# A change to a kernel

A Trainium2 kernel in Tile. Each change is traced through the code before it is run; then its result is given, and at the end why.

## The inputs

From the reference program:

~~~python
kernel_name = 'mk_xattn_ffn_d2_seqx_r8_1f17cd'
~~~

The reference program's inputs, by name, type and shape:

~~~text
x: float32 [8, 128, 512]
ctx_4096: float32 [8, 128, 512]
mask_1x1xSxS2_ff0: float32 [1, 1, 128, 128]
L0_xattn_Wq: float32 [512, 512]
L0_xattn_bq: float32 [512]
L0_xattn_Wk: float32 [512, 512]
L0_xattn_bk: float32 [512]
L0_ffn_W: float32 [512, 512]
L0_ffn_b: float32 [512]
L0_ffn_A: float32 [64, 512]
L0_ffn_B: float32 [512, 64]
L0_ffn_gate_w: float32 [4, 512]
L0_ffn_gate_b: float32 [4]
L1_xattn_q_proj_w: float32 [4096, 512]
L1_xattn_k_proj_w: float32 [1024, 512]
L1_xattn_v_proj_w: float32 [1024, 512]
L1_xattn_o_proj_w: float32 [512, 4096]
L1_xattn_q_norm_w: float32 [128]
L1_xattn_k_norm_w: float32 [128]
L1_ffn_gate_w: int32 [512, 1792]
L1_ffn_gate_z: int32 [4, 1792]
L1_ffn_gate_s: float32 [4, 1792]
L1_ffn_up_w: int32 [512, 1792]
L1_ffn_up_z: int32 [4, 1792]
L1_ffn_up_s: float32 [4, 1792]
L1_ffn_down_w: int32 [1792, 512]
L1_ffn_down_z: int32 [14, 512]
L1_ffn_down_s: float32 [14, 512]
~~~

## The kernel

This version passes the check below.

~~~python
import math
from contextlib import ExitStack, nullcontext
import concourse.bass as bass
import concourse.tile as tile
from concourse import mybir
from concourse.masks import make_identity
from concourse._compat import with_exitstack
F32 = mybir.dt.float32
F32R = mybir.dt.float32r
I32 = mybir.dt.int32
AF = mybir.ActivationFunctionType
ALU = mybir.AluOpType
AX = mybir.AxisListType
PSUM = bass.MemoryType.PSUM
P = 128
D = 512
KT = D // P
NB = 8
HB = 4
TOK = HB * P
NG = 8
NREP = 4
HD = 128
SQ = 32
NQ = P // SQ
IC = 1792
NI = IC // P
LN_EPS = 1e-5
RMS_EPS = 1e-5
def f32(ap):
    return ap.bitcast(F32)
@with_exitstack
def tile_layers(ctx: ExitStack, tc: tile.TileContext, t, out: bass.AP):
    nc = tc.nc
    def pool(stack, name, bufs, space=None, side="left"):
        kw = {"side": side}
        if space is not None:
            kw["space"] = space
        return stack.enter_context(tc.tile_pool(name=name, bufs=bufs, reuse_waits="tile", **kw))
    const = pool(ctx, "const", 1)
    stage = pool(ctx, "stage", 3)
    small = pool(ctx, "small", 3)
    big = pool(ctx, "big", 2)
    dram = ctx.enter_context(tc.tile_pool(name="dram", bufs=1, space=bass.MemoryType.DRAM))
    ident = const.tile([P, P], F32, name="ident")
    make_identity(nc, ident)
    nhalf = const.tile([P, 16], F32, name="nhalf")
    nc.vector.memset(nhalf, -0.5)
    def split_pool(h, lo, src):
        nc.gpsimd.tensor_scalar(h, src, 1.0, 1.0, ALU.mult, ALU.mult)
        nc.gpsimd.tensor_tensor(lo, src, f32(h), ALU.subtract)
    def split_fast(h, lo, src):
        nc.scalar.copy(h, src)
        nc.vector.tensor_tensor(lo, src, f32(h), ALU.subtract)
    def load_split(dram_ap, h, lo, split, n=D):
        s = stage.tile([P, D], F32, name="wstage")
        nc.sync.dma_start(s[:, :n], dram_ap)
        split(h, lo, s[:, :n])
    def mm3(o, ah, al, bh, bl, start, stop):
        nc.tensor.matmul(o, ah, bl, start=start, stop=False)
        nc.tensor.matmul(o, ah, bh, start=False, stop=False)
        nc.tensor.matmul(o, al, bh, start=False, stop=stop)
    def layernorm_stats(x):
        st = small.tile([P, 6], F32, name="bnst")
        nc.vector.bn_stats(st, x)
        mv = small.tile([P, 2], F32, name="mv")
        nc.vector.bn_aggr(mv, st)
        rstd = small.tile([P, 1], F32, name="rstd")
        nc.gpsimd.tensor_scalar(rstd, mv[:, 1:2], 1.0, LN_EPS, ALU.mult, ALU.add)
        nc.gpsimd.tensor_tensor(rstd, rstd, nhalf[:, 0:1], ALU.pow)
        return mv, rstd
    def layernorm_x(x, stats=None):
        mv, rstd = stats or layernorm_stats(x)
        xn = stage.tile([P, D], F32, name="xn", bufs=2)
        nc.vector.tensor_scalar(xn, x, mv[:, 0:1], rstd, ALU.subtract, ALU.mult)
        return xn
    def layernorm_t(xn, nh, nl, cols, ps_tr, extra=None, tag="tr"):
        tp = ps_tr.tile([P, KT, P], F32, name=tag)
        for k in range(KT):
            nc.tensor.transpose(tp[:, k, :], xn[:, k * P : (k + 1) * P], ident)
        nc.scalar.copy(nh[:, :, cols], tp)
        nc.vector.tensor_tensor(nl[:, :, cols], tp, f32(nh[:, :, cols]), ALU.subtract)
        if extra is not None:
            nc.scalar.copy(extra[:, :, cols], tp)
    def layernorm_T(hf, ps_tr, extra=None):
        nh = big.tile([P, KT, TOK], F32R, name="xnT_h")
        nl = big.tile([P, KT, TOK], F32R, name="xnT_l")
        for b in range(HB):
            layernorm_t(layernorm_x(xs[hf][:, b, :]), nh, nl, slice(b * P, (b + 1) * P), ps_tr, extra)
        return nh, nl
    xs = [const.tile([P, HB, D], F32, name=f"xs{hf}") for hf in range(2)]
    NE = 5
    LAG = 3
    skv = ctx.enter_context(ExitStack())
    cpool = pool(skv, "cpool", 1, side="right")
    kvp = pool(skv, "kvp", 2, side="right")
    s0 = ctx.enter_context(ExitStack())
    w0 = pool(s0, "w0", 1)
    l0 = pool(s0, "l0", 1)
    cTh = [cpool.tile([P, KT, TOK], F32R, name=f"cT_h{hf}") for hf in range(2)]
    cTl = [cpool.tile([P, KT, TOK], F32R, name=f"cT_l{hf}") for hf in range(2)]
    def load_ctxT(hf, split):
        for k in range(KT):
            load_split(
                t["ctxT"][k * P : (k + 1) * P, hf * TOK : (hf + 1) * TOK],
                cTh[hf][:, k, :], cTl[hf][:, k, :], split,
            )
    ps_kv = pool(skv, "ps_kv", 3, PSUM, "right")
    sln = skv.enter_context(ExitStack())
    ps_tr = pool(sln, "ps_tr", 2, PSUM, "right")
    ps_s = pool(s0, "ps_s", 1, PSUM)
    ps_mm = pool(s0, "ps_mm", 2, PSUM)
    wts = {}
    def tile_w0(nm):
        wts[nm] = tuple(
            w0.tile([P, KT, D], F32R, name=("wq0_" if nm == "WqT" else "wkf0_") + p) for p in "hl"
        )
    tile_w0("WqT")
    tile_w0("WkT")
    def load_w0(nm, split):
        h, lo = wts[nm]
        for k in range(KT):
            load_split(t[nm][k * P : (k + 1) * P, :], h[:, k, :], lo[:, k, :], split)
    bq_sb = w0.tile([P, KT], F32, name="bq_sb")
    bk_sb = w0.tile([P, KT], F32, name="bk_sb")
    b0 = w0.tile([P, D], F32, name="b0")
    gb = w0.tile([P, 4], F32, name="gb")
    ag = w0.tile([P, KT, P], F32, name="ag")
    bTh, bTl = (w0.tile([P, D], F32R, name=f"bT_{p}") for p in "hl")
    nc.vector.memset(ag[:, :, 68:128], 0.0)
    scale0 = 1.0 / math.sqrt(D)
    def proj_T(w, src, bias, dst):
        for j in range(KT):
            ps = ps_mm.tile([P, TOK], F32, name="mm")
            cols = slice(j * P, (j + 1) * P)
            for k in range(KT):
                mm3(
                    ps, w[0][:, k, cols], w[1][:, k, cols], src[0][:, k, :], src[1][:, k, :],
                    k == 0, k == KT - 1,
                )
            nc.scalar.activation(dst[:, j, :], ps, AF.Identity, bias=bias[:, j : j + 1])
    def layer0(hf):
        xt = xs[hf]
        xn = layernorm_T(hf, ps_tr)
        kT = l0.tile([P, KT, TOK], F32, name="k0T", bufs=2)
        proj_T(wts["WkT"], (cTh[hf], cTl[hf]), bk_sb, kT)
        yield
        qT = l0.tile([P, KT, TOK], F32, name="qx", bufs=2)
        proj_T(wts["WqT"], xn, bq_sb, qT)
        yield
        sp = ps_s.tile([P, HB, P], F32, name="s")
        for b in range(HB):
            cols = slice(b * P, (b + 1) * P)
            for j in range(KT):
                nc.tensor.matmul(
                    sp[:, b, :], qT[:, j, cols], kT[:, j, cols], start=(j == 0), stop=(j == KT - 1)
                )
        nm = small.tile([P, HB], F32, name="nm")
        nc.vector.tensor_reduce(nm, sp, AX.X, ALU.max, negate=True)
        nms = l0.tile([P, HB], F32, name="nms")
        nc.vector.tensor_scalar(nms, nm, scale0, None, ALU.mult)
        pr = l0.tile([P, HB, P], F32, name="p0")
        sm = small.tile([P, HB], F32, name="sm")
        for b in range(HB):
            nc.scalar.activation(
                pr[:, b, :], sp[:, b, :], AF.Exp, bias=nms[:, b : b + 1], scale=scale0,
                accum_out=sm[:, b : b + 1],
            )
        rs = small.tile([P, HB], F32, name="rs")
        nc.vector.reciprocal(rs, sm)
        yield
        tp = ps_tr.tile([P, HB, P], F32, name="tr")
        for b in range(HB):
            nc.tensor.transpose(tp[:, b, :], pr[:, b, :], ident)
        pTh = l0.tile([P, HB, P], F32R, name="p0T")
        pTl = l0.tile([P, HB, P], F32, name="p0").bitcast(F32R)
        nc.scalar.copy(pTh, tp)
        nc.vector.tensor_tensor(pTl, tp, f32(pTh), ALU.subtract)
        for b in range(HB):
            ch, cl = (l0.tile([P, D], F32R, name=f"cn_{p}", bufs=1) for p in "hl")
            load_split(t["ctx"][hf * HB + b], ch, cl, split_pool)
            ps = ps_mm.tile([P, D], F32, name="mm")
            mm3(ps, pTh[:, b, :], pTl[:, b, :], ch, cl, True, True)
            nc.vector.scalar_tensor_tensor(
                xt[:, b, :], ps, rs[:, b : b + 1], xt[:, b, :], ALU.mult, ALU.add
            )
        yield
        xf = l0.tile([P, KT, TOK], F32, name="qx", bufs=2)
        nh, nl = layernorm_T(hf, ps_tr, xf)
        for b in range(HB):
            nc.gpsimd.tensor_tensor(xt[:, b, :], xt[:, b, :], b0, ALU.add)
        yield
        agp = ps_s.tile([P, HB, P], F32, name="s")
        for b in range(HB):
            cols = slice(b * P, (b + 1) * P)
            for k in range(KT):
                nc.tensor.matmul(
                    agp[:, b, :], xf[:, k, cols], ag[:, k, :], start=(k == 0), stop=(k == KT - 1)
                )
        gs = l0.tile([P, HB, 4], F32, name="gs")
        nc.vector.tensor_tensor(
            gs, agp[:, :, 64:68], gb.unsqueeze(1).to_broadcast([P, HB, 4]), ALU.add
        )
        gm = l0.tile([P, HB], F32, name="gm")
        nc.vector.tensor_reduce(gm, gs, AX.X, ALU.max)
        ge = l0.tile([P, HB, 4], F32, name="ge")
        nc.vector.tensor_tensor(ge, gs, gm.unsqueeze(2).to_broadcast([P, HB, 4]), ALU.subtract)
        nc.scalar.activation(ge, ge, AF.Exp)
        gsum = l0.tile([P, HB], F32, name="gsum")
        nc.vector.tensor_reduce(gsum, ge, AX.X, ALU.add)
        nc.vector.reciprocal(gsum, gsum)
        nc.vector.tensor_tensor(ge, ge, gsum.unsqueeze(2).to_broadcast([P, HB, 4]), ALU.mult)
        top = l0.tile([P, HB], F32, name="top")
        nc.vector.tensor_reduce(top, ge, AX.X, ALU.max)
        rtop = l0.tile([P, HB], F32, name="rtop")
        nc.vector.reciprocal(rtop, top)
        fac = l0.tile([P, HB, 4], F32, name="fac")
        nc.vector.tensor_tensor(fac[:, :, 0], top, rtop, ALU.mult)
        hi = l0.tile([P, HB, 4], F32, name="ghi")
        lo_ = l0.tile([P, HB, 4], F32, name="glo")
        nc.vector.tensor_copy(hi[:, :, 3], gs[:, :, 3])
        nc.vector.tensor_tensor(hi[:, :, 2], gs[:, :, 2], gs[:, :, 3], ALU.max)
        nc.vector.tensor_tensor(hi[:, :, 1], gs[:, :, 1], hi[:, :, 2], ALU.max)
        nc.vector.tensor_copy(lo_[:, :, 1], gs[:, :, 0])
        nc.vector.tensor_tensor(lo_[:, :, 2], gs[:, :, 1], lo_[:, :, 1], ALU.max)
        nc.vector.tensor_tensor(lo_[:, :, 3], gs[:, :, 2], lo_[:, :, 2], ALU.max)
        nc.vector.tensor_tensor(fac[:, :, 1:4], hi[:, :, 1:4], lo_[:, :, 1:4], ALU.is_gt)
        nc.vector.tensor_tensor(
            fac[:, :, 1:4], fac[:, :, 1:4], fac[:, :, 0:1].to_broadcast([P, HB, 3]), ALU.mult
        )
        hm = l0.tile([P, HB, P], F32, name="p0")
        for j, (a, z) in enumerate(((0, 8), (8, 16), (16, 32), (32, 64))):
            nc.vector.tensor_tensor(
                hm[:, :, 64 + a : 64 + z], agp[:, :, a:z], fac[:, :, j : j + 1].to_broadcast([P, HB, z - a]),
                ALU.mult,
            )
        nc.scalar.copy(hm[:, :, 0:64].bitcast(F32R), hm[:, :, 64:128])
        nc.vector.tensor_tensor(
            hm[:, :, 64:128].bitcast(F32R), hm[:, :, 64:128], hm[:, :, 0:64], ALU.subtract
        )
        yield
        tp = ps_tr.tile([P, HB, P], F32, name="tr")
        for b in range(HB):
            nc.tensor.transpose(tp[:, b, :], hm[:, b, :], ident)
        hmT = l0.tile([P, HB, P], F32R, name="p0T")
        nc.scalar.copy(hmT, tp)
        wh, wl = wts["WT"]
        for b in range(HB):
            cols = slice(b * P, (b + 1) * P)
            ps = ps_mm.tile([P, D], F32, name="mm")
            for k in range(KT):
                mm3(ps, nh[:, k, cols], nl[:, k, cols], wh[:, k, :], wl[:, k, :], k == 0, False)
            nc.tensor.matmul(ps, hmT[:, b, :], bTl, start=False, stop=False)
            nc.tensor.matmul(ps, hmT[:, b, :], bTh, start=False, stop=True)
            nc.vector.tensor_tensor(xt[:, b, :], ps, xt[:, b, :], ALU.add)
    wk_st, cT_st = (l0.tile([P, KT, TOK], F32, name="qx", bufs=2) for _ in range(2))
    wq_st = l0.tile([P, KT, TOK], F32, name="k0T", bufs=2)
    for k in range(KT):
        rows = slice(k * P, (k + 1) * P)
        nc.sync.dma_start(cT_st[:, k, :], t["ctxT"][rows, 0:TOK])
        nc.sync.dma_start(wk_st[:, k, :], t["WkT"][rows, :])
    for b in range(HB):
        nc.sync.dma_start(xs[0][:, b, :], t["x"][b])
    nc.sync.dma_start(bk_sb, t["bk"])
    nc.sync.dma_start(bq_sb, t["bq"])
    for k in range(KT):
        nc.sync.dma_start(wq_st[:, k, :], t["WqT"][k * P : (k + 1) * P, :])
    h, lo = wts["WkT"]
    for k in range(KT):
        split_fast(cTh[0][:, k, :], cTl[0][:, k, :], cT_st[:, k, :])
        split_fast(h[:, k, :], lo[:, k, :], wk_st[:, k, :])
    h, lo = wts["WqT"]
    for k in range(KT):
        (split_pool if k > 1 else split_fast)(h[:, k, :], lo[:, k, :], wq_st[:, k, :])
    A, B = layer0(0), layer0(1)
    next(A)
    load_ctxT(1, split_pool)
    for b in range(HB):
        nc.sync.dma_start(xs[1][:, b, :], t["x"][HB + b])
    nc.sync.dma_start(b0, t["ffn_b"].to_broadcast([P, D]))
    nc.sync.dma_start(gb, t["gate_b"].to_broadcast([P, 4]))
    nc.sync.dma_start(ag[:, :, 0:64], t["AT"].rearrange("(k p) r -> p k r", p=P))
    nc.sync.dma_start(ag[:, :, 64:68], t["gwT"].rearrange("(k p) r -> p k r", p=P))
    bs = stage.tile([P, D], F32, name="wstage")
    nc.sync.dma_start(bs[0:64, :], t["BT"])
    nc.sync.dma_start(bs[64:128, :], t["BT"])
    split_pool(bTh, bTl, bs)
    next(B)
    next(A)
    tile_w0("WT")
    load_w0("WT", split_pool)
    next(B)
    done = False
    order = [A, B]
    while order:
        for it in list(order):
            try:
                next(it)
            except StopIteration:
                order.remove(it)
    def rms_factor(ssq, n, kind):
        ms = small.tile([P, 4], F32, name="ms" + kind)
        nc.gpsimd.tensor_scalar(ms[:, :n], ssq, 1.0 / HD, RMS_EPS, ALU.mult, ALU.add)
        r = small.tile([P, 4], F32, name="rr" + kind)
        nc.gpsimd.tensor_tensor(r[:, :n], ms[:, :n], nhalf[:, :n], ALU.pow)
        return r
    wqn = const.tile([P, HD], F32, name="wqn")
    wkn = const.tile([P, HD], F32, name="wkn")
    nc.sync.dma_start(wqn, t["qnw"].to_broadcast([P, HD]))
    nc.sync.dma_start(wkn, t["knw"].to_broadcast([P, HD]))
    nc.vector.scalar_tensor_tensor(wkn, wkn, 1.0 / math.sqrt(HD), wqn, ALU.mult, ALU.mult)
    kT_d, v_d = {}, {}
    for g in range(NG):
        for hf in range(2):
            kT_d[g, hf] = dram.tile([P, NQ, HB * SQ], F32, name=f"kT_d{g}_{hf}")
            v_d[g, hf] = dram.tile([2, P, HB * HD], F32, name=f"v_d{g}_{hf}")
    kvw, kvo = {}, {}
    def kv_load(g):
        wst = kvw[g] = kvp.tile([P, KT, 2 * HD], F32, name="wkv", bufs=1)
        nc.sync.dma_start(wst, t["kvT"][g].rearrange("(k p) n -> p k n", p=P))
    def kv_cut(g):
        wst = kvw[g]
        wh, wl = kvw[g] = tuple(kvp.tile([P, KT, 2 * HD], F32R, name=f"wkv_{p}") for p in "hl")
        for k in range(KT):
            split_fast(wh[:, k, :], wl[:, k, :], wst[:, k, :])
    def kv_part(g, hf, b0_):
        wh, wl = kvw[g]
        if b0_ == 0:
            kvo[g, hf] = (
                kvp.tile([P, HB, HD], F32, name="kn", bufs=1),
                kvp.tile([P, HB, HD], F32R, name="vh"),
                kvp.tile([P, HB, HD], F32R, name="vl"),
            )
        kn, vh, vl = kvo[g, hf]
        ps = ps_kv.tile([P, 2, 2 * HD], F32, name="kv")
        for i in range(2):
            cols = slice((b0_ + i) * P, (b0_ + i + 1) * P)
            for k in range(KT):
                mm3(
                    ps[:, i, :], cTh[hf][:, k, cols], cTl[hf][:, k, cols], wh[:, k, :], wl[:, k, :],
                    k == 0, k == KT - 1,
                )
        ssq = small.tile([P, 2], F32, name="kssq")
        for i in range(2):
            junk = small.tile([P, HD], F32, name="junk", bufs=2)
            nc.scalar.activation(junk, ps[:, i, 0:HD], AF.Square, accum_out=ssq[:, i : i + 1])
        bs = slice(b0_, b0_ + 2)
        nc.scalar.copy(vh[:, bs, :], ps[:, :, HD:])
        nc.vector.tensor_tensor(vl[:, bs, :], ps[:, :, HD:], f32(vh[:, bs, :]), ALU.subtract)
        rk = rms_factor(ssq, 2, "k")
        for i in range(2):
            nc.vector.scalar_tensor_tensor(
                kn[:, b0_ + i, :], ps[:, i, 0:HD], rk[:, i : i + 1], wkn, ALU.mult, ALU.mult
            )
    def kv_out(g, hf):
        kn, vh, vl = kvo.pop((g, hf))
        nc.sync.dma_start(v_d[g, hf][0], f32(vh).rearrange("p b d -> p (b d)"))
        nc.sync.dma_start(v_d[g, hf][1], f32(vl).rearrange("p b d -> p (b d)"))
        kb = kvp.tile([P, NQ, HB, SQ], F32, name="kT", bufs=1)
        nc.vector.transpose(
            kb.rearrange("p j b a -> p b j a"), kn.rearrange("p b (j c) -> p b j c", c=SQ)
        )
        nc.sync.dma_start(kT_d[g, hf], kb.rearrange("p j b a -> p j (b a)"))
    def kv_group(g):
        kv_load(g)
        kv_cut(g)
        for hf in range(2):
            for b0_ in (0, 2):
                kv_part(g, hf, b0_)
            kv_out(g, hf)
    for g in range(4):
        kv_group(g)
    s0.close()
    sg_sb = const.tile([P, NI, KT], F32, name="sg_sb")
    su_sb = const.tile([P, NI, KT], F32, name="su_sb")
    sd_sb = const.tile([P, KT, NI], F32, name="sd_sb")
    l1s = ctx.enter_context(ExitStack())
    pst = pool(l1s, "pst", 5)
    pk = pool(l1s, "pk", 2)
    wk = pool(l1s, "wk", 2)
    pwq = pool(l1s, "pwq", 7)
    pv = pool(l1s, "pv", 2)
    ppr = pool(l1s, "ppr", 2)
    mask_sb = wk.tile([P, NQ, P], F32, name="mask_sb", bufs=1)
    MS = ("gate", "up", "down")
    zc = wk.tile([P, len(MS), NI, D // SQ], F32, name="zc", bufs=1)
    ps_q = pool(l1s, "ps_q", 2, PSUM)
    blocks = [(g, hf) for g in range(NG - 2) for hf in range(2)]
    blocks += [(NG - 2, 0), (NG - 1, 0), (NG - 1, 1), (NG - 2, 1)]
    wsets, wset = [], []
    for j, (g, hf) in enumerate(blocks):
        if j == 0 or blocks[j - 1][0] != g:
            wsets.append((g, HB * j))
        wset.append(len(wsets) - 1)
    NU = NG * NB
    xn1 = []
    wq, wo, kTt, vht, vlt = ({} for _ in range(5))
    qps, qss, rqs, qbs, pbs, q_d, p_d, qTs, sps, nms, sms, prs, tps, pTs, avs, aTs, pos = ({} for _ in range(17))
    staged = {}
    def load_dma(kind, v, k):
        g = wsets[v][0]
        w = staged[kind, v, k] = pst.tile([P, D], F32, name="wst")
        if kind == "q":
            src = t["qpT"][k * P : (k + 1) * P, g * D : (g + 1) * D]
        else:
            src = t["opT"][(g * NREP + k) * HD : (g * NREP + k + 1) * HD, :]
        nc.sync.dma_start(w, src)
    def wo_tiles():
        return tuple(pwo.tile([P, D], F32R, name=f"wo_{p}") for p in "hl")
    def load_cut(kind, v, k):
        h, lo = wo_tiles() if kind == "o" else (pwq.tile([P, D], F32R, name=f"wq_{p}") for p in "hl")
        src = staged.pop((kind, v, k))
        nc.scalar.copy(h, src)
        (nc.gpsimd if v else nc.vector).tensor_tensor(lo, src, f32(h), ALU.subtract)
        (wq if kind == "q" else wo)[v, k] = (h, lo)
    def k_load(g, hf):
        kTt[g, hf] = pk.tile([P, NQ, HB, SQ], F32, name="kT")
        nc.sync.dma_start(
            kTt[g, hf].rearrange("p i b a -> p i (b a)"), kT_d[g, hf].rearrange("(i c) j e -> (c j) i e", c=SQ)
        )
    def v_load(g, hf):
        for i, (d, p) in enumerate(((vht, "h"), (vlt, "l"))):
            d[g, hf] = pv.tile([P, HB, HD], F32R, name=f"v{p}")
            nc.sync.dma_start(
                f32(d[g, hf]).rearrange("p b d -> p (b d)"), v_d[g, hf][i].rearrange("(j c) e -> c j e", j=NQ)
            )
    def q_mm(u, ks):
        j, i = divmod(u, HB)
        v, cols = wset[j], slice(i * P, (i + 1) * P)
        nh, nl = xn1[blocks[j][1]]
        if ks[0] == 0:
            qps[u] = ps_q.tile([P, D], F32, name="mm")
        for k in ks:
            mm3(qps[u], nh[:, k, cols], nl[:, k, cols], *wq[v, k], k == 0, k == KT - 1)
    def q_ssq(u):
        ssq = qss[u] = small.tile([P, NREP], F32, name="qssq")
        for r in range(NREP):
            junk = wk.tile([P, HD], F32, name="junkq", bufs=1)
            nc.scalar.activation(
                junk, qps[u][:, r * HD : (r + 1) * HD], AF.Square, accum_out=ssq[:, r : r + 1]
            )
    def q_rms(u):
        rqs[u] = rms_factor(qss.pop(u), NREP, "q")
    def q_turn(u):
        q = wk.tile([P, NREP, HD], F32, name="q", bufs=1)
        nc.vector.tensor_tensor(
            q, qps.pop(u).rearrange("p (r d) -> p r d", d=HD),
            rqs.pop(u).unsqueeze(2).to_broadcast([P, NREP, HD]), ALU.mult,
        )
        qb = qbs[u] = wk.tile([P, NQ, NREP, SQ], F32, name="qb", bufs=1)
        nc.vector.transpose(
            qb.rearrange("p j r a -> p r j a"), q.rearrange("p r (j c) -> p r j c", c=SQ)
        )
    def write(src, name):
        d = dram.tile([P, NQ, NREP * SQ], F32, name=name)
        nc.sync.dma_start(d, src.rearrange("p j i a -> p j (i a)"))
        return d
    def read(dst, d):
        nc.sync.dma_start(dst, d.rearrange("(i c) j e -> (c j) i e", c=SQ))
    def q_write(u):
        q_d[u] = write(qbs.pop(u), f"q_d{u}")
    def q_read(u):
        qTs[u] = wk.tile([P, NQ, NREP * SQ], F32, name="qT", bufs=6)
        read(qTs[u], q_d[u])
    def s_mm(u):
        j, i = divmod(u, HB)
        sp = sps[u] = ps_s.tile([P, NQ, P], F32, name="s")
        for r in range(NQ):
            nc.tensor.matmul(
                sp[:, r, :], qTs[u][:, r, :], kTt[blocks[j]][:, :, i, :], start=True, stop=True
            )
    def s_max(u):
        sp = sps[u]
        nc.vector.tensor_tensor(sp, sp, mask_sb, ALU.add)
        nms[u] = small.tile([P, NQ], F32, name="nm")
        nc.vector.tensor_reduce(nms[u], sp, AX.X, ALU.max, negate=True)
    def s_exp(u):
        pr = prs[u] = ppr.tile([P, NQ, P], F32, name="pr")
        sm = sms[u] = small.tile([P, NQ], F32, name="sm")
        for r in range(NQ):
            nc.scalar.activation(
                pr[:, r, :], sps[u][:, r, :], AF.Exp, bias=nms[u][:, r : r + 1], accum_out=sm[:, r : r + 1]
            )
    def s_norm(u):
        rs = small.tile([P, NQ], F32, name="rs")
        nc.vector.reciprocal(rs, sms[u])
        pr = prs[u]
        nc.gpsimd.tensor_tensor(pr, pr, rs.unsqueeze(2).to_broadcast([P, NQ, P]), ALU.mult)
    def p_turn(u):
        pb = pbs[u] = wk.tile([P, NQ, NQ, SQ], F32, name="pb", bufs=1)
        nc.vector.transpose(
            pb.rearrange("p j i a -> p i j a"), prs.pop(u).rearrange("p i (j c) -> p i j c", c=SQ)
        )
    def p_write(u):
        p_d[u] = write(pbs.pop(u), f"p_d{u}")
    def p_read(u):
        tps[u] = wk.tile([P, NREP, P], F32, name="pT")
        read(tps[u], p_d[u])
    def p_cut(u):
        ph, pl = pTs[u] = tuple(pat.tile([P, NREP, P], F32R, name=f"pT_{p}") for p in "hl")
        nc.scalar.copy(ph, tps[u])
        nc.gpsimd.tensor_tensor(pl, tps[u], f32(ph), ALU.subtract)
    def av_mm(u):
        j, i = divmod(u, HB)
        av = avs[u] = ps_o.tile([P, NQ, P], F32, name="o")
        vh, vl = vht[blocks[j]][:, i, :], vlt[blocks[j]][:, i, :]
        ph, pl = pTs[u]
        nc.tensor.matmul(av, vl, ph, start=True, stop=False)
        nc.tensor.matmul(av, vh, ph, start=False, stop=False)
        nc.tensor.matmul(av, vh, pl, start=False, stop=True)
    def av_cut(u):
        ah, al = aTs[u] = tuple(pat.tile([P, NREP, P], F32R, name=f"aT_{p}") for p in "hl")
        nc.scalar.copy(ah, avs[u])
        nc.vector.tensor_tensor(al, avs[u], f32(ah), ALU.subtract)
    def o_mm(u):
        j, i = divmod(u, HB)
        ah, al = aTs[u]
        po = pos[u] = ps_o.tile([P, D], F32, name="o")
        for r in range(NREP):
            mm3(po, ah[:, r, :], al[:, r, :], *wo[wset[j], r], r == 0, r == NREP - 1)
    def o_add(u):
        j, i = divmod(u, HB)
        x = xs[blocks[j][1]][:, i, :]
        nc.vector.tensor_tensor(x, pos[u], x, ALU.add)
    wint = {
        (m, c): dram.tile([P, D], F32, name=f"wint_{m}{c}") for m in ("gate", "up", "down") for c in range(NI)
    }
    def int_dma(m, c):
        wi = staged[m, c] = wk.tile([P, NREP, P], F32, name="qT", bufs=6).bitcast(I32).rearrange("p r c -> p (r c)")
        nc.sync.dma_start(wi, t[m + "_w"][c * P : (c + 1) * P, :])
    def int_sub(m, c):
        z = wk.tile([P, NREP, HD], F32, name="q", bufs=1).rearrange("p r d -> p (r d)")
        nc.vector.transpose(
            z.rearrange("p (b a) -> p b a", a=SQ),
            zc[:, MS.index(m), c, :].unsqueeze(2).to_broadcast([P, D // SQ, SQ]),
        )
        wi = staged.pop((m, c))
        wf = wi.bitcast(F32)
        nc.scalar.copy(wf, wi)
        nc.gpsimd.tensor_tensor(wi.bitcast(F32R), wf, z, ALU.subtract)
        staged[m, c] = wf
    def int_store(m, c):
        nc.sync.dma_start(wint[m, c], staged.pop((m, c)))
    early, et = {}, {}
    def spare(p):
        return pwq.tile([P, D], F32R, name=f"wq_{p}")
    def early_w(m, c):
        et[m, c] = spare("h" if m == "gate" else "l")
        nc.sync.dma_start(f32(et[m, c]), wint[m, c])
    def early_unit(m, g, c):
        i = len(fill)
        p, n = {"q": (ps_q, "mm"), "s": (ps_s, "s"), "t": (ps_tr, "tr"), "o": (ps_o, "o")}[BANKS[-1 - i]]
        ps = p.tile([P, D], F32, name=n)
        nh, nl = xn2[0]
        w = et[m, c][:, g * P : (g + 1) * P]
        nc.tensor.matmul(ps, w, nl[:, g, :], start=True, stop=False)
        nc.tensor.matmul(ps, w, nh[:, g, :], start=False, stop=True)
        s = (sg_sb if m == "gate" else su_sb)[:, c, g : g + 1]
        if g % 2 == 0:
            et[m, c, g] = wk.tile([P, NREP, P], F32, name="qT", bufs=6).rearrange("p r c -> p (r c)")
            nc.scalar.activation(et[m, c, g], ps, AF.Copy, scale=s)
        else:
            d = et[m, c, g - 1]
            if m == "gate" and g == 1:
                a2 = wk.tile([P, NREP, P], F32, name="qT", bufs=6).rearrange("p r c -> p (r c)")
                nc.scalar.activation(a2, ps, AF.Copy, scale=s)
                nc.gpsimd.tensor_tensor(d, d, a2, ALU.add)
            else:
                nc.vector.scalar_tensor_tensor(d, ps, s, d, ALU.mult, ALU.add)
    def early_sum(m, c):
        nc.gpsimd.tensor_tensor(et[m, c, 0], et[m, c, 0], et[m, c, 2], ALU.add)
    def early_gate(c):
        th = early[c] = fth.tile([P, TOK], F32, name="the")
        nc.scalar.activation(th, et["gate", c, 0], AF.Tanh, scale=0.5)
        nc.vector.scalar_tensor_tensor(th, th, 1.0, et["gate", c, 0], ALU.add, ALU.mult)
    def early_up(c):
        th = early[c]
        nc.vector.scalar_tensor_tensor(th, th, 0.5, et["up", c, 0], ALU.mult, ALU.mult)
    tasks = {}
    def at(n, kind, fn, *a):
        tasks.setdefault((n, kind), []).append((fn, a))
    cuts = {("q", 1): (-6, -5, -4, 0), ("q", 8): (45, 48, 51, 52), ("o", 6): (44, 45, 46, 47), ("o", 7): (48, 49, 50, 51)}
    order = []
    for v, (g, u0) in enumerate(wsets[1:], 1):
        for kind, n0 in (("q", u0 - 11), ("o", u0 - 7)):
            order += [(n, kind, v, k) for k, n in enumerate(cuts.get((kind, v), range(n0, n0 + KT)))]
    for n, kind, v, k in sorted(order):
        at(n, "cut", load_cut, kind, v, k)
        at(max(n - 2, -7), "load", load_dma, kind, v, k)
    for k in range(KT):
        at(k // 2 - 3, "load", load_dma, "o", 0, k)
        at(k // 2 - 1, "cut", lambda k=k: split_fast(*wo[0, k], staged.pop(("o", 0, k))))
    for j, (g, hf) in enumerate(blocks[1:], 1):
        at(HB * j - 6, "load", k_load, g, hf)
        at(HB * j - 5, "load", v_load, g, hf)
    for i in range(3 * NI):
        m, c = MS[i % 3], i // 3
        at(i * 4 // 3, "int", int_dma, m, c)
        at(i * 4 // 3 + 1, "sub", int_sub, m, c)
        at(i * 4 // 3 + 2, "store", int_store, m, c)
    for c in range(NE):
        for m in ("gate", "up"):
            at(NU - 8 + c, "load", early_w, m, c)
    fill = [(m, g, c) for c in range(NE) for m in ("gate", "up") for g in range(KT)]
    later = []
    def fillers(count):
        for _ in range(count):
            m, g, c = fill.pop(0)
            early_unit(m, g, c)
            for it in later:
                it[0] -= 1
            while later and later[0][0] <= 0:
                later.pop(0)[1]()
            if g == KT - 1:
                later.append([1, lambda m=m, c=c: early_sum(m, c)])
                later.append([4, lambda m=m, c=c: (early_gate if m == "gate" else early_up)(c)])
    def norm_x(b):
        xnb[b] = layernorm_x(xs[b // HB][:, b % HB, :], xst[b])
    def norm_turn(b):
        hf, i = divmod(b, HB)
        if i == 0:
            xn2[hf] = tuple(big.tile([P, KT, TOK], F32R, name=f"xnT_{p}") for p in "hl")
        layernorm_t(xnb[b], *xn2[hf], slice(i * P, (i + 1) * P), ps_tr)
    FILL = {}
    for n, m in zip(range(NU - 7, NU), (4, 4, 4, 4, 4, 4, 2)):
        FILL[n, o_mm] = m
    BANKS = "qtqs" "qtqs" "qtqs" "qtqs" "qtqs" "qsqs" "qs" "sqsqtoqsto" "otot"
    xn2, xnb, xst = {}, {}, {}
    norms = {}
    for b in range(NB):
        norms[NU - (3 if b < HB else 1) * HB + b % HB] = b
    ROUND = [
        "load", "int", (0, av_cut), "kv", (6, q_rms), (1, p_cut), (3, s_mm), (7, q_mm, range(KT)), "cut",
        (5, q_read), "store", (2, p_read), (3, s_max), (3, s_exp), (6, q_turn), (6, q_write), (3, s_norm),
        (7, q_ssq), "sub", (0, o_mm), (1, av_mm), (3, p_turn), (3, p_write), (0, o_add),
    ]
    def round_(n):
        for it in ROUND:
            if isinstance(it, str):
                for fn, a in tasks.get((n, it), []):
                    fn(*a)
            elif 0 <= n + it[0] < NU:
                it[1](n + it[0], *it[2:])
            if it[1] is q_turn and n - 1 in norms:
                norm_x(norms[n - 1])
            if it[1] is s_exp and n - 2 in norms:
                norm_turn(norms[n - 2])
            if not isinstance(it, str):
                fillers(FILL.get((n, it[1]), 0))
        if n in norms:
            b = norms[n]
            xst[b] = layernorm_stats(xs[b // HB][:, b % HB, :])
    nc.sync.dma_start(sg_sb, t["gsT"].rearrange("(c p) g -> p c g", p=P))
    nc.sync.dma_start(su_sb, t["usT"].rearrange("(c p) g -> p c g", p=P))
    nc.sync.dma_start(sd_sb, t["dsT"].rearrange("(c p) g -> p c g", p=P))
    for i in range(NQ):
        nc.sync.dma_start(zc[i * SQ : (i + 1) * SQ].bitcast(I32).rearrange("p m c b -> p (m c b)"), t["zc"])
    nc.vector.tensor_copy(zc, zc.bitcast(I32))
    for k in range(KT):
        load_dma("q", 0, k)
    xn1.extend(layernorm_T(hf, ps_tr) for hf in range(2))
    sln.close()
    ps_s = pool(l1s, "ps_s1", 2, PSUM)
    for k in range(KT):
        load_cut("q", 0, k)
    for r in range(NREP):
        nc.sync.dma_start(mask_sb[r * SQ : (r + 1) * SQ], t["mask"].rearrange("(i a) c -> a i c", a=SQ))
    for g in range(4, NG - 2):
        kv_group(g)
    k_load(*blocks[0])
    v_load(*blocks[0])
    kv_load(NG - 2)
    kv_cut(NG - 2)
    kv_load(NG - 1)
    with tc.manual_schedule():
        def kv(n, g, hf, *b0s):
            for b0_ in b0s:
                at(n, "kv", kv_part, g, hf, b0_)
            if 2 in b0s:
                at(n, "kv", kv_out, g, hf)
        kv(-7, NG - 2, 0, 0, 2)
        at(-7, "cut", kv_cut, NG - 1)
        kv(-6, NG - 2, 1, 0)
        kv(-5, NG - 2, 1, 2)
        kv(-4, NG - 1, 0, 0)
        kv(-3, NG - 1, 0, 2)
        kv(-2, NG - 1, 1, 0, 2)
        for n in range(-7, NU):
            if n == -1:
                skv.close()
                fth = pool(ctx, "fth", NE, side="right")
                pwo = pool(l1s, "pwo", 8, side="right")
                pat = pool(l1s, "pat", 2, side="right")
                ps_tr = pool(l1s, "ps_tr1", 2, PSUM)
                ps_o = pool(l1s, "ps_o", 2, PSUM)
                for k in range(KT):
                    wo[0, k] = wo_tiles()
            round_(n)
        norm_turn(NB - 2)
        fillers(3)
        norm_x(NB - 1)
        fillers(len(fill) - 4)
        norm_turn(NB - 1)
        fillers(len(fill))
        while later:
            later.pop(0)[1]()
    l1s.close()
    fw = pool(ctx, "fw", 3)
    fa = pool(ctx, "fa", 1)
    fh = pool(ctx, "fh", LAG)
    fp = pool(ctx, "fp", 2, side="right")
    ps_f = pool(ctx, "ps_f", 4, PSUM)
    acc = fa.tile([P, KT, 2, TOK], F32, name="acc")
    def weights(m, c):
        wf = fw.tile([P, D], F32R, name=f"wf_{m}")
        nc.sync.dma_start(f32(wf), wint[m, c])
        return wf
    def unit(eng, wf, g, rhs, s, dst, first, hs=(0, 1)):
        ps = ps_f.tile([P, 2, TOK], F32, name="f")
        w = wf[:, g * P : (g + 1) * P]
        for hf in hs:
            rh, rl = rhs(hf)
            nc.tensor.matmul(ps[:, hf, :], w, rl, start=True, stop=False)
            nc.tensor.matmul(ps[:, hf, :], w, rh, start=False, stop=True)
        sl = slice(hs[0], hs[-1] + 1)
        ps, dst = ps[:, sl, :], dst[:, sl, :]
        if first:
            nc.scalar.activation(dst, ps, AF.Copy, scale=s)
        elif eng == "A":
            a2 = fa.tile([P, 2, TOK], F32, name="tmp", bufs=2)[:, sl, :]
            nc.scalar.activation(a2, ps, AF.Copy, scale=s)
            nc.gpsimd.tensor_tensor(dst, dst, a2, ALU.add)
        else:
            nc.vector.scalar_tensor_tensor(dst, ps, s, dst, ALU.mult, ALU.add)
    def late(c):
        return nc.vector if c == ORDER[-1] else nc.gpsimd
    hts, wfs, gu, ths = {}, {}, {}, {}
    def up_unit(m, g, c):
        s_sb = sg_sb if m == "gate" else su_sb
        if g == 0:
            wfs[m] = weights(m, c)
        a = 0 if c == ORDER[-1] else g - g % 2
        if g == a:
            gu[m, g] = fp.tile([P, 2, TOK], F32, name=f"{m}{g}", bufs=2)
        unit(
            "V", wfs[m], g, lambda hf: (xn2[hf][0][:, g, :], xn2[hf][1][:, g, :]),
            s_sb[:, c, g : g + 1], gu[m, a], g == a, (1,) if c < NE else (0, 1),
        )
    def part(ap, c):
        return ap[:, 1:, :] if c < NE else ap
    def merge(m, c):
        a, b = (part(gu[m, g], c) for g in (0, 2))
        late(c).tensor_tensor(a, a, b, ALU.add)
    def silu(c):
        ga = part(gu["gate", 0], c)
        ths[c] = fh.tile([P, 2, TOK], F32, name="th", bufs=3)
        th = part(ths[c], c)
        nc.scalar.activation(th, ga, AF.Silu)
    def gated(c):
        th = hts[c] = ths.pop(c)
        nc.vector.tensor_tensor(part(th, c), part(th, c), part(gu["up", 0], c), ALU.mult)
    def cast(c):
        th = hts[c]
        hh, hl = (fh.tile([P, 2, TOK], F32R, name=f"h_{p}") for p in "hl")
        if c < NE and c != ORDER[-1]:
            nc.scalar.copy(hh[:, 0, :], early[c])
        nc.scalar.copy(part(hh, c), part(th, c))
        hts[c] = (th, hh, hl)
    def rest(c):
        th, hh, hl = hts[c]
        if c < NE and c != ORDER[-1]:
            late(c).tensor_tensor(hl[:, 0, :], early[c], f32(hh[:, 0, :]), ALU.subtract)
        late(c).tensor_tensor(part(hl, c), part(th, c), part(f32(hh), c), ALU.subtract)
    def on_act(c):
        i = ORDER.index(c)
        return (1,3) if i==11 else (3,)
    def down_unit(o, c, hs=None, eng=None):
        if o == 0 and hs != (1,):
            wfs["down", c] = weights("down", c)
        hh, hl = first_h if hs == (0,) else hts[c][1:]
        if eng is None:
            eng = "A" if o in on_act(c) else "V"
        unit(
            eng, wfs["down", c], o, lambda hf: (hh[:, hf, :], hl[:, hf, :]),
            sd_sb[:, o, c : c + 1], acc[:, o], c == ORDER[0], hs or (0, 1),
        )
    first_h = []
    def first_half():
        c = ORDER[-1]
        first_h.extend(fh.tile([P, 1, TOK], F32R, name=f"h1_{p}", bufs=1) for p in "hl")
        nc.scalar.copy(first_h[0][:, 0, :], early[c])
        nc.gpsimd.tensor_tensor(first_h[1][:, 0, :], early[c], f32(first_h[0][:, 0, :]), ALU.subtract)
    ORDER = [c for i in range(NE - 1) for c in (NE + i, i + 1)] + list(range(2 * NE - 1, NI)) + [0]
    DOWN = {i: (i - LAG,) for i in range(LAG, NI + LAG)}
    def emit(seq, i):
        c = ORDER[i] if i < NI else NI
        for it in seq.split():
            k, j = it[0], it[1:]
            if k in "gu" and c < NI:
                m = "gate" if k == "g" else "up"
                merge(m, c) if j == "m" else up_unit(m, int(j), c)
            elif k == "a":
                down_unit(int(j), ORDER[-1], (0,))
            elif k == "d":
                for p in DOWN.get(i, ()):
                    down_unit(int(j), ORDER[p])
            elif k in "SHCL" and c < NI:
                {"S": silu, "H": gated, "C": cast, "L": rest}[k](c)
    for i in range(NI - 1):
        if i == NI - 6:
            first_half()
        a = f"a{i - NI + 5} " if i >= NI - 5 else ""
        emit(f"g0 d0 g2 g1 u0 g3 gm d1 u2 {a}u1 d3 d2 u3 um S" + (" H C L" if i < NI - 2 else ""), i)
    ET = mybir.EngineType
    with tc.manual_schedule(engines={ET.PE, ET.DVE, ET.Activation, ET.Pool}):
        c = ORDER[-1]
        p = iter([(o, ORDER[i]) for i in range(NI - 1 - LAG, NI - 1) for o in range(KT)])
        def downs(engs):
            for e in engs:
                down_unit(*next(p), eng=e)
        up_unit("gate", 0, c)
        up_unit("gate", 1, c)
        downs("A")
        up_unit("gate", 2, c)
        up_unit("gate", 3, c)
        gated(ORDER[-2])
        downs("A")
        up_unit("up", 0, c)
        silu(c)
        cast(ORDER[-2])
        rest(ORDER[-2])
        up_unit("up", 1, c)
        downs("V")
        up_unit("up", 2, c)
        up_unit("up", 3, c)
        downs("V")
        gated(c)
        cast(c)
        downs("AV")
        rest(c)
        downs("VAVVAV")
        for o, e in zip(range(KT), "VAVV"):
            down_unit(o, c, (1,), e)
        for hf in range(2):
            xt = xs[hf]
            for b in range(0, HB, 2):
                tp = ps_f.tile([P, 2, TOK], F32, name="f")
                for i in range(2):
                    cols = slice((b + i) * P, (b + i + 1) * P)
                    for o in range(KT):
                        nc.tensor.transpose(tp[:, i, o * P : (o + 1) * P], acc[:, o, hf, cols], ident)
                for i in range(2):
                    nc.vector.tensor_tensor(xt[:, b + i, :], tp[:, i, :], xt[:, b + i, :], ALU.add)
                    nc.sync.dma_start(out[hf * HB + b + i], xt[:, b + i, :])
def kernel(**inputs):
    import numpy as np
    import concourse.bacc as bacc
    from concourse.bass_utils import run_bass_kernel_spmd
    g = {k: np.asarray(v) for k, v in inputs.items()}
    kp = g["L1_xattn_k_proj_w"].T.reshape(D, NG, HD)
    vp = g["L1_xattn_v_proj_w"].T.reshape(D, NG, HD)
    lay = {
        "x": g["x"],
        "ctx": g["ctx_4096"],
        "ctxT": g["ctx_4096"].reshape(NB * P, D).T,
        "mask": g["mask_1x1xSxS2_ff0"].reshape(P, P),
        "WqT": g["L0_xattn_Wq"].T,
        "WkT": g["L0_xattn_Wk"].T,
        "bq": g["L0_xattn_bq"].reshape(KT, P).T,
        "bk": g["L0_xattn_bk"].reshape(KT, P).T,
        "WT": g["L0_ffn_W"].T,
        "ffn_b": g["L0_ffn_b"].reshape(1, D),
        "AT": g["L0_ffn_A"].T,
        "BT": g["L0_ffn_B"].T,
        "gwT": g["L0_ffn_gate_w"].T,
        "gate_b": g["L0_ffn_gate_b"].reshape(1, 4),
        "qpT": g["L1_xattn_q_proj_w"].T,
        "kvT": np.concatenate([kp, vp], axis=2).transpose(1, 0, 2),
        "opT": g["L1_xattn_o_proj_w"].T,
        "qnw": g["L1_xattn_q_norm_w"].reshape(1, HD),
        "knw": g["L1_xattn_k_norm_w"].reshape(1, HD),
        "gate_w": g["L1_ffn_gate_w"].reshape(KT, P, NI, P).transpose(2, 1, 0, 3).reshape(NI * P, D),
        "gsT": g["L1_ffn_gate_s"].T,
        "up_w": g["L1_ffn_up_w"].reshape(KT, P, NI, P).transpose(2, 1, 0, 3).reshape(NI * P, D),
        "usT": g["L1_ffn_up_s"].T,
        "down_w": g["L1_ffn_down_w"],
        "dsT": g["L1_ffn_down_s"].T,
    }
    zs = [g[f"L1_ffn_{m}_z"].reshape(KT, NI, P).transpose(1, 0, 2).reshape(NI, D) for m in ("gate", "up")]
    zs.append(g["L1_ffn_down_z"])
    lay["zc"] = np.stack(zs).reshape(3, NI, D // SQ, SQ).transpose(3, 0, 1, 2).reshape(SQ, 3 * NI * D // SQ)
    lay = {k: np.ascontiguousarray(v) for k, v in lay.items()}
    nc = bacc.Bacc("TRN2", target_bir_lowering=False, num_devices=1)
    aps, arrays = {}, {}
    for k, a in lay.items():
        arrays[f"in_{k}"] = a
        aps[k] = nc.dram_tensor(f"in_{k}", a.shape, mybir.dt.from_np(a.dtype), kind="ExternalInput").ap()
    o = nc.dram_tensor("out_0", (NB, P, D), F32, kind="ExternalOutput").ap()
    with tile.TileContext(nc, schedule_with_timeline_sim=True) as tc:
        tile_layers(tc, aps, o)
    r = run_bass_kernel_spmd(nc, [arrays], core_ids=[0])
    return r.results[0]["out_0"]
~~~

## The check

Each version is built for the chip and then run in the instruction-level simulator with its race detector on. The run must end, and the outputs must be finite and agree with the reference within bounds. A version can fail by a data race, a semaphore race, a deadlock, NaN or inf, wrong values, a read of memory that it has not written, or a refusal by the build. The simulator fills memory that was never written with NaN and refuses most reads of bytes that still belong to an earlier tile. Tile gives a tile its slot at its first write; tiles of one tag take their slots in the order in which the code first writes them, while other ready work may be reordered; a deadlock over slots is found when the kernel is built.

## Change 1, to the kernel above

~~~diff
--- before.py
+++ after.py
@@ -396,7 +396,7 @@
     xn1 = []
     wq, wo, kTt, vht, vlt = ({} for _ in range(5))
     qps, qss, rqs, qbs, pbs, q_d, p_d, qTs, sps, nms, sms, prs, tps, pTs, avs, aTs, pos = ({} for _ in range(17))
-    staged = {}
+    staged, ready = {}, {}
     def load_dma(kind, v, k):
         g = wsets[v][0]
         w = staged[kind, v, k] = pst.tile([P, D], F32, name="wst")
@@ -405,10 +405,13 @@
         else:
             src = t["opT"][(g * NREP + k) * HD : (g * NREP + k + 1) * HD, :]
         nc.sync.dma_start(w, src)
-    def wo_tiles():
-        return tuple(pwo.tile([P, D], F32R, name=f"wo_{p}") for p in "hl")
+    def wo_tiles(v):
+        return tuple(pwo.tile([P, D], F32R, name=f"wo{v % 2}_{p}") for p in "hl")
     def load_cut(kind, v, k):
-        h, lo = wo_tiles() if kind == "o" else (pwq.tile([P, D], F32R, name=f"wq_{p}") for p in "hl")
+        if (kind, v, k) in ready:
+            h, lo = ready[kind, v, k]
+        else:
+            h, lo = wo_tiles(v) if kind == "o" else (pwq.tile([P, D], F32R, name=f"wq_{p}") for p in "hl")
         src = staged.pop((kind, v, k))
         nc.scalar.copy(h, src)
         (nc.gpsimd if v else nc.vector).tensor_tensor(lo, src, f32(h), ALU.subtract)
@@ -576,6 +579,11 @@
     def early_up(c):
         th = early[c]
         nc.vector.scalar_tensor_tensor(th, th, 0.5, et["up", c, 0], ALU.mult, ALU.mult)
+    def first_o(k):
+        h, lo = wo[0, k]
+        src = staged.pop(("o", 0, k))
+        nc.scalar.copy(h, src)
+        (nc.gpsimd if k == 3 else nc.vector).tensor_tensor(lo, src, f32(h), ALU.subtract)
     tasks = {}
     def at(n, kind, fn, *a):
         tasks.setdefault((n, kind), []).append((fn, a))
@@ -586,10 +594,10 @@
             order += [(n, kind, v, k) for k, n in enumerate(cuts.get((kind, v), range(n0, n0 + KT)))]
     for n, kind, v, k in sorted(order):
         at(n, "cut", load_cut, kind, v, k)
-        at(max(n - 2, -7), "load", load_dma, kind, v, k)
+        at(max(n - (1 if (kind, v) == ("o", 1) else 2), -7), "load", load_dma, kind, v, k)
     for k in range(KT):
         at(k // 2 - 3, "load", load_dma, "o", 0, k)
-        at(k // 2 - 1, "cut", lambda k=k: split_fast(*wo[0, k], staged.pop(("o", 0, k))))
+        at(k // 2 - 1, "cut" if k < 2 else "cut0", first_o, k)
     for j, (g, hf) in enumerate(blocks[1:], 1):
         at(HB * j - 6, "load", k_load, g, hf)
         at(HB * j - 5, "load", v_load, g, hf)
@@ -622,17 +630,17 @@
             xn2[hf] = tuple(big.tile([P, KT, TOK], F32R, name=f"xnT_{p}") for p in "hl")
         layernorm_t(xnb[b], *xn2[hf], slice(i * P, (i + 1) * P), ps_tr)
     FILL = {}
-    for n, m in zip(range(NU - 7, NU), (4, 4, 4, 4, 4, 4, 2)):
-        FILL[n, o_mm] = m
-    BANKS = "qtqs" "qtqs" "qtqs" "qtqs" "qtqs" "qsqs" "qs" "sqsqtoqsto" "otot"
+    for n in range(NU - 7, NU):
+        FILL[n, s_exp] = FILL[n, o_mm] = 2
+    BANKS = "qstq" * 7 + "sqtsqos" "tqsot"
     xn2, xnb, xst = {}, {}, {}
     norms = {}
     for b in range(NB):
         norms[NU - (3 if b < HB else 1) * HB + b % HB] = b
     ROUND = [
-        "load", "int", (0, av_cut), "kv", (6, q_rms), (1, p_cut), (3, s_mm), (7, q_mm, range(KT)), "cut",
-        (5, q_read), "store", (2, p_read), (3, s_max), (3, s_exp), (6, q_turn), (6, q_write), (3, s_norm),
-        (7, q_ssq), "sub", (0, o_mm), (1, av_mm), (3, p_turn), (3, p_write), (0, o_add),
+        "load", "int", (5, q_read), "store", (2, p_read), "kv0", "cut0", (0, av_cut), (6, q_rms), (1, p_cut),
+        (3, s_mm), (7, q_mm, range(KT)), "cut", (3, s_max), (3, s_exp), "kv", (6, q_turn), (6, q_write),
+        (3, s_norm), (7, q_ssq), "sub", (0, o_mm), (1, av_mm), (3, p_turn), (3, p_write), "kvout", (0, o_add),
     ]
     def round_(n):
         for it in ROUND:
@@ -643,8 +651,8 @@
                 it[1](n + it[0], *it[2:])
             if it[1] is q_turn and n - 1 in norms:
                 norm_x(norms[n - 1])
-            if it[1] is s_exp and n - 2 in norms:
-                norm_turn(norms[n - 2])
+            if it[1] is o_mm and n - 1 in norms:
+                norm_turn(norms[n - 1])
             if not isinstance(it, str):
                 fillers(FILL.get((n, it[1]), 0))
         if n in norms:
@@ -673,33 +681,33 @@
     kv_cut(NG - 2)
     kv_load(NG - 1)
     with tc.manual_schedule():
-        def kv(n, g, hf, *b0s):
-            for b0_ in b0s:
-                at(n, "kv", kv_part, g, hf, b0_)
-            if 2 in b0s:
-                at(n, "kv", kv_out, g, hf)
-        kv(-7, NG - 2, 0, 0, 2)
-        at(-7, "cut", kv_cut, NG - 1)
-        kv(-6, NG - 2, 1, 0)
-        kv(-5, NG - 2, 1, 2)
-        kv(-4, NG - 1, 0, 0)
-        kv(-3, NG - 1, 0, 2)
-        kv(-2, NG - 1, 1, 0, 2)
+        for n, parts in zip(range(-7, -2), ((0, 1, 2), (3,), (4,), (5,), (6,))):
+            for i in parts:
+                g, hf = NG - 2 + i // 4, i // 2 % 2
+                at(n, "kv", kv_part, g, hf, i % 2 * 2)
+                if i % 2:
+                    at(n, "kvout", kv_out, g, hf)
+        at(-7, "kvout", kv_cut, NG - 1)
+        at(-2, "kv0", kv_part, NG - 1, 1, 2)
+        at(-2, "kv0", kv_out, NG - 1, 1)
+        def entry_done():
+            nonlocal fth, pwo, pat, ps_tr, ps_o
+            skv.close()
+            fth = pool(ctx, "fth", NE, side="right")
+            pwo = pool(l1s, "pwo", 4, side="right")
+            pat = pool(l1s, "pat", 2, side="right")
+            ps_tr = pool(l1s, "ps_tr1", 2, PSUM)
+            ps_o = pool(l1s, "ps_o", 2, PSUM)
+            for k in range(KT):
+                ready["o", 1, k] = wo_tiles(1)
+            for k in range(KT):
+                wo[0, k] = wo_tiles(0)
+        fth = pwo = pat = ps_o = None
+        at(-1, "kv0", entry_done)
         for n in range(-7, NU):
-            if n == -1:
-                skv.close()
-                fth = pool(ctx, "fth", NE, side="right")
-                pwo = pool(l1s, "pwo", 8, side="right")
-                pat = pool(l1s, "pat", 2, side="right")
-                ps_tr = pool(l1s, "ps_tr1", 2, PSUM)
-                ps_o = pool(l1s, "ps_o", 2, PSUM)
-                for k in range(KT):
-                    wo[0, k] = wo_tiles()
             round_(n)
-        norm_turn(NB - 2)
-        fillers(3)
         norm_x(NB - 1)
-        fillers(len(fill) - 4)
+        fillers(7)
         norm_turn(NB - 1)
         fillers(len(fill))
         while later:
~~~

### Trace

1. The hunks in order.
   - `ready` is added beside `staged`.
   - `wo_tiles(v)` uses tags `wo0_*`/`wo1_*` by parity, and `load_cut` takes tiles from `ready` when they are there.
   - `first_o` replaces the lambda for `wo[0, k]`; its low part goes to Pool for k = 3.
   - Loads for ("o", 1) move to n-1, and first cuts for k = 2, 3 move to "cut0".
   - `FILL` becomes 2 after `s_exp` and 2 after `o_mm`; `BANKS` is new.
   - `ROUND` is reordered, with "kv0", "cut0" and "kvout" added.
   - `norm_turn` moves to after `o_mm`, one round after the round in `norms`.
   - The k/v parts are redistributed, with `kv_out` split from `kv_part`.
   - `entry_done` closes `skv` and opens pools in round -1; the tail fillers change.

2. Python binding. `entry_done` declares `nonlocal fth, pwo, pat, ps_tr, ps_o`. `ps_tr` is bound earlier in `tile_layers`, and the others are set to None before the rounds begin. `early_unit`, `norm_turn`, `p_cut` and `av_mm` read the same cells at call time. `first_o` for k = 0, 1 runs in "cut" of round -1, after "kv0" has filled `wo[0, k]`. For k = 2, 3 it runs in "cut0" of round 0. Every name is bound before use.

3. Output-weight tiles. Before: 8 buffers each of `wo_h`/`wo_l`. Now: 4 each of four tags, so 16 tiles of 2 KiB either way. Does a set overwrite the one two before it?
   - `wsets` starts are 0, 8, 16, 24, 32, 40, 48, 52, 60.
   - v = 2 cuts at 9..12, and v = 0 last serves unit 7.
   - v = 7 cuts at 48..51, and v = 5 last serves unit 47.
   - v = 8 cuts at 53..56, and v = 6 last serves 51.
   Each old reader precedes its new writer. The `ready` tiles for v = 1 are first written in rounds 1..4, and v = 3 follows later.

4. Staging, `pst` with 5 buffers. In round -2 the live tiles are o0 k = 0..3 (loaded at -3 and -2) and q1 k = 3, five in all. Round -1 cuts two. Round 0 loads o1 k = 0, giving four. The new load lead does not exceed five here.

5. Engines of `first_o`. `nc.gpsimd.tensor_tensor` reads `src` and `f32(h)`, both in SBUF. Pool cannot touch PSUM, but no PSUM operand appears, so this is legal.

6. Filler counts. `fill` has 5 * 2 * 4 = 40 entries. `BANKS` has 28 + 7 + 5 = 40. Seven rounds of 4 take 28; the tail takes 7 and then 5. `BANKS[-1 - i]` with `i = len(fill)` after the pop runs from index 0 to 39, in range. `xn2[0]` is complete after `norm_turn(3)` in round 56, and fillers start in round 57. `norm_x` in the `q_turn` place precedes `norm_turn` in the `o_mm` place of the same round.

7. The k/v parts, by hand. `i = 0, 1, 2` in round -7 give (6, 0, b0 = 0), (6, 0, b0 = 2) and (6, 1, b0 = 0). Then -6 has (6, 1, 2), -5 has (7, 0, 0), -4 has (7, 0, 2), -3 has (7, 1, 0), and "kv0" of -2 has (7, 1, 2). All eight parts are present. The outs are (6, 0) in "kvout" of -7, (6, 1) in -6, (7, 0) in -4 and (7, 1) in -2.

8. Is `kn` free each time it is taken again? `kv_part` with `b0_ == 0` makes `kvp.tile([P, HB, HD], F32, name="kn", bufs=1)`. There is one slot. Round -7 in emitted order:
   - part (6, 0, 0) writes kn(6,0)[0:2] on DVE through `scalar_tensor_tensor`;
   - part (6, 0, 2) writes kn(6,0)[2:4];
   - part (6, 1, 0) makes kn(6,1) and writes its blocks 0 and 1 on DVE;
   - "kvout", much later in `ROUND`, runs `kv_out(6, 0)`, whose `nc.vector.transpose(kb..., kn...)` reads kn(6,0).
   The first write of kn(6,1) needs the only slot, which is released only after the transpose of kn(6,0). That transpose stands behind the write on the same Vector queue. The previous order had `kv_out` directly after part 2, before any part of (6, 1).

9. Can the scheduler lift the transpose ahead? These rounds lie inside `with tc.manual_schedule():` with no engine restriction, whereas the final section names engines explicitly. The name and its use mean that the written order is the issue order; its implementation is not printed. The Trainium skill's PSUM page says the VectorE queue is strict FIFO, so once issued in this order the transpose cannot pass the waiting write. The wait is a cycle: new kn write, slot release, old transpose, behind the new write. If free reordering were allowed, the transpose would be ready and the cycle would open.

10. The same check on the sibling tags. `vh` and `vl` take the default 2 buffers, so (6, 0) and (6, 1) fit together. `kv_cut(7)` takes the second `wkv_h`/`wkv_l` slot, while group 6 keeps the first. `kT` with one buffer is written only in `kv_out`, one after another. `ps_kv` has 3 buffers and every part drains its own. After round -7, each later `kn` is taken after the previous out: -5 after -6, and -3 after -4. Only the third part in round -7 breaks the rule.

11. Pool closing. `entry_done` runs after `kv_out(7, 1)` of round -2, so no later code uses `cTh`, `ps_kv` or `kvp`. Tile's release waits carry the memory reuse.

12. Weighing. Bindings, weight tags, staging and fillers hold. The `kn` tag is oversubscribed in the first manual round: two tiles are live in one slot, with the releasing reader later on the same in-order queue. This does not depend on timing. Tile would wait rather than overwrite, so stale data is unlikely, and the forecast is a deadlock over slots found at build. The remaining doubt is whether manual scheduling keeps strict order.

Verdict before the run: it deadlocks (chance of passing: 7 in 100).

### Result

The version deadlocked.

~~~text
DeadlockException: Deadlock detected!
Tile kn_2607 (needed by I-2646, InstTensorScalarPtr from kernel.py::352) is waiting for a slot of tag 'kn' (without tag= or offset=, a tile's tag is its name) of pool 'kvp' (bufs=1); all of that tag's slots are held by kn_2528.
Tile mm_2759 (needed by I-2760, InstMatmult from kernel.py::60) is waiting for a slot of tag 'mm' (without tag= or offset=, a tile's tag is its name) of pool 'ps_q' (bufs=2); all of that tag's slots are held by mm_2515, mm_2678.
If the tiles on a line above must be live at the same time, raise bufs= for their tag or give some of them another tag.
  line 907, in kernel: with tile.TileContext(nc, schedule_with_timeline_sim=True) as tc:
~~~

## Trying a fix

Step 8 found it: kn_2528 is (6, 0)'s tile, kn_2607 is (6, 1)'s, and I-2646 is its first write. The mm line follows: mm_2515 needs q_turn(0), queued behind I-2646 on Vector. The repair must put kv_out(6, 0) before the third part.

~~~diff
--- before.py
+++ after.py
@@ -687,5 +687,5 @@
                 at(n, "kv", kv_part, g, hf, i % 2 * 2)
                 if i % 2:
-                    at(n, "kvout", kv_out, g, hf)
+                    at(n, "kv" if i == 1 else "kvout", kv_out, g, hf)
         at(-7, "kvout", kv_cut, NG - 1)
         at(-2, "kv0", kv_part, NG - 1, 1, 2)
~~~

Round -7's "kv" list becomes two parts, `kv_out(6, 0)`, third part, so the transpose reading the old `kn` precedes the new write. The later outs already precede the next `kn`. `ps_q` then drains: `q_turn(u)` comes a round after `q_mm(u)`, before `q_mm(u + 2)`. `kT` gains no second live tile, and `pst` peaks at five, `qT` at six, within their buffers. A fault hidden behind the first, perhaps in the reordered tail, is the remaining risk. Chance of passing: 88 in 100.

The patched version passed the check.

The run confirms that filing `kv_out(6, 0)` before the third part removes both waits; the patched version was not run on a chip. The patch cures the fault for the check. It gives up only the delay of that one out to "kvout"; the other outs keep their places. A second `kn` buffer was not tried.

## Why change 1 failed

The deciding rule, one slot and a releasing reader written after the next first write on the same in-order queue, comes from the code and the message. Before the change the same `bufs=1` was safe, since `kv` filed `kv_out` under "kv" straight after the `b0_ = 2` part, and no part of the next half came in between.

On a chip. The build stops while the instructions are being ordered, so no program exists and nothing reaches a chip.

The trace in hindsight. Step 8 decided it, by listing the emitted order of round -7. Step 9 tied this to in-order Vector issue, resting on an unprinted implementation of `manual_schedule`; the deadlock supports that reading and bears on the doubt left in step 12. The message's second line, over `ps_q`, was not foreseen, but it cleared with the first.

To carry over. When a change splits a producer from the consumer that releases its tile inside a manually ordered section, list the first writes and last uses of each tag's tiles in written order. A first write that finds all `bufs` slots of its tag held must not stand ahead, on an in-order queue or through a dependency, of the use that would free its slot. Look above all at a round that holds parts of more than one tile of a tag, as round -7 held parts of both halves of group 6.
